# A change to a kernel

A Trainium2 kernel in raw Bass. Each change is traced through the code before it is run; then its result is given, and at the end why.

## The inputs

The reference program's inputs, by name, type and shape:

~~~text
L0_attn_X: float32 [4, 512, 512]
L0_attn_ln_w: float32 [512]
L0_attn_ln_b: float32 [512]
L0_attn_W_in: float32 [512, 1536]
L0_attn_W_out: float32 [512, 512]
L0_ffn_gate_w: float32 [512, 64]
L0_ffn_bias: float32 [64]
L0_ffn_w_gate: float32 [64, 512, 192]
L0_ffn_w_up: float32 [64, 512, 192]
L0_ffn_w_down: float32 [64, 192, 512]
L0_ffn_ws_gate: float32 [512, 192]
L0_ffn_ws_up: float32 [512, 192]
L0_ffn_ws_down: float32 [192, 512]
~~~

## The kernel

This version passes the check below. Parts that the changes do not touch are left out, as marked.

~~~python
from contextlib import ExitStack
import concourse.bass as bass
import numpy as np
from concourse import mybir
F32 = mybir.dt.float32
F32R = mybir.dt.float32r
U32 = mybir.dt.uint32
ALU = mybir.AluOpType
ACT = mybir.ActivationFunctionType
AX = mybir.AxisListType.X
D = 512
T = 2048
NT = 16
B = 4
S = 512
NH = 16
DH = 32
E = 64
K = 6
F = 192
FH = 96
CAP = 96
NG = 8
KG = 4
ROW = D + E
EPS = 1e-5
BIG = 3.0e38
KB = 1024
NR, NB = 6, 6
NU = 4 * B
R_MASK, R_V8, R_GT, R_EQ, R_KEY = 14, 15, 16, 20, 21
R_GTT, R_REST, R_SEL, R_SELW, R_WTS = 1, 2, 3, 4, 5
NP = 8
C_ID, C_LM, C_IE, C_TK, C_N = 0, 128, 192, 256, 272
def shape_constants():
    c = np.zeros((128, C_N), np.float32)
    p = np.arange(128)
    c[:, C_ID:C_ID + 128] = np.eye(128)
    g = np.arange(NG)
    c[:, C_LM:C_LM + 64] = (g[None, :] < g[:, None]).astype(np.float32).reshape(1, 64)
    c[:, C_IE:C_IE + 64] = np.arange(E)[None, :]
    c[:, C_TK:C_TK + 16] = T - (np.arange(NT)[None, :] * 128 + p[:, None])
    rot = DH // 2
    inv = (np.float32(1.0) / np.float32(10000.0) ** (np.arange(0, rot, 2, dtype=np.float32) / np.float32(rot))).astype(np.float32)
    ang = np.repeat((np.arange(S, dtype=np.float32)[:, None] * inv[None, :]).astype(np.float32), 2, axis=-1)
    r = np.zeros((DH, 2, S), np.float32)
    r[:, 0, :] = 1.0
    r[:rot, 0, :] = np.cos(ang).T
    r[:rot, 1, :] = np.sin(ang).T * np.where(np.arange(rot) % 2 == 0, -1.0, 1.0)[:, None]
    return c, (np.tile(r, (4, 1, 1)) * np.sqrt(1.0 / np.sqrt(DH))).astype(np.float32)
def loaded(f, x, n):
    q, r = x // 2, x // 2 % NR
    times = (E // 2 - 1 - r) // NR + 1
    return 16 * n * (times * f.n + q // NR + 1)
def macaron_kernel(nc, X_in, ln_w, ln_b, W_in, W_out, gate_w, bias, w_gate, w_up, w_down,
                   ws_gate, ws_up, ws_down, consts, rope, out):
    x_rows = X_in.rearrange("b s d -> (b s) d")
    o_rows = out.rearrange("b s d -> (b s) d")
    with ExitStack() as ctx:
        base = 16 * 1024 + 128
        names = {}
        def at(name, off, shape, dt=F32):
            names[name] = names.get(name, 0) + 1
            return nc.alloc_sbuf_tensor_at(f"{name}_{names[name]}", shape, dt, offset=base + off)
        def sem(name):
            return ctx.enter_context(nc.semaphore(name))
        X = at("X", 0, [128, NT, D])
# ... lines 68 to 72 left out
        ps = [ctx.enter_context(nc.psum_tensor(f"ps{i}", [128, 2, 512], F32)) for i in range(4)]
        def bank(i):
            return ps[i // 2][:, i % 2, :]
# ... lines 76 to 80 left out
        ya_d, yb_d, yc_d = [nc.dram_tensor(n, [T, D], F32, kind="Internal").ap() for n in ("ya_d", "yb_d", "yc_d")]
        wp_d = nc.dram_tensor("wp_d", [128, 2, 4, 3 * D], F32, kind="Internal").ap()
        AW = 156 * KB
# ... lines 84 to 87 left out
        AT = 35 * KB
        St = [at("St", AT + 16 * KB * j, [98, 2, 4, S], F32R) for j in range(3)]
        xT = [at("xT", AT + 48 * KB + 8 * KB * j, [128, 4, S], F32R) for j in range(2)]
        V = [at("V", AT + 64 * KB + 8 * KB * j, [128, 4, D]) for j in range(2)]
        PT = [at("PT", AT + 80 * KB + 2 * KB * j, [128, S]) for j in range(NP)]
        Y1 = at("Y1", AT + 16 * KB, [128, NT, D])
        HL = at("HL", AT + 104 * KB, [128, 4, S], F32R)
# ... lines 95 to 98 left out
        ZH = [at("ZH", o + 8 * KB + 2 * KB * j, [128, D]) for j in range(2)]
# ... lines 100 to 107 left out
        OP, NM = [at("sm", o + 608 + 64 * j, [128, NT]) for j in range(2)]
        VEa, SQa, TMa = [at("sm", AW + 48 * KB + 128 * j, [128, 2, NT]) for j in range(3)]
        def hi(k):
            return HL[:, 1 + k, :]
        def lo(k):
            return HL[:, 3 * k, :].bitcast(F32)
# ... lines 114 to 127 left out
        w_hi, w_lo = sem("w_hi"), sem("w_lo")
        s_gu = [sem(f"s_gu{r}") for r in range(NR)]
        s_dn = [sem(f"s_dn{r}") for r in range(NR)]
        s_xn = [sem(f"s_xn{r}") for r in range(8)]
        s_buf = [[sem(f"s_buf{n}_{r}") for r in range(NB)] for n in range(2)]
        s_w, s_y = sem("s_w"), sem("s_y")
        s_out = [sem(f"s_out{r}") for r in range(2)]
        s_ys = [sem(f"s_ys{r}") for r in range(4)]
        s_all = sem("s_all")
        f_bs, f_mv, f_ve, f_ln, f_sq, f_rs, f_xn, f_tr, f_xT, f_lg = [sem("f_" + x) for x in (
            "bs", "mv", "ve", "ln", "sq", "rs", "xn", "tr", "xT", "lg")]
        f_up, f_si, f_hs, f_dn, f_shc = [sem("f_" + x) for x in ("up", "si", "hs", "dn", "shc")]
        f_sc, f_step, f_pst, f_kT, f_dens, f_cnd, f_fst, f_fT, f_tokd = [sem("f_" + x) for x in (
            "sc", "step", "pst", "kT", "dens", "cnd", "fst", "fT", "tokd")]
        f_bT, f_bTs, f_gt, f_gu, f_sg, f_h, f_d, f_ev = [sem("f_" + x) for x in ("bT", "bTs", "gt", "gu", "sg", "h", "d", "ev")]
        class Ffn:
            def __init__(f, n, y, ring_at, gw_at, ws_at, A1, A2):
                f.n, f.y = n, y
                f.ring = [(at("gu", g * KB, [128, 4, 4, F]), at("wd", d * KB, [128, 3, D])) for g, d in ring_at]
                f.gw = at("gw", gw_at * KB, [128, 4, E])
                f.wsgu = at("wsgu", ws_at * KB, [128, 2, 4, F])
                f.wsd = at("wsd", (ws_at + 6) * KB, [128, 2, D])
                A1, A2 = A1 * KB, A2 * KB
                f.xnT = at("xnT", A1, [128, 4, T])
                f.XN = at("XN", A1 + 32 * KB, [128, 4, D])
                f.xn = [f.XN[:, j, :] for j in range(4)]
                if n == 0:
                    XM = at("XM", A2 + 20 * KB, [128, 4, D])
                    f.xn += [XM[:, j, :] for j in range(4)]
                f.buf = [at("buf", A1 + j * 2304, [CAP, ROW]) for j in range(NB)]
                o = A1 + NB * 2304
                f.bufT = [at("bufT", o + j * 1536, [128, 4, CAP]) for j in range(4)]
                o += 4 * 1536
                f.sg = [at("sg", o + j * 1152, [128, 3 * CAP]) for j in range(2)]
                o += 2 * 1152
                f.h = [at("h", o + j * 1152, [128, 3 * CAP]) for j in range(2)]
                o += 2 * 1152
                f.osb = [at("osb", o + j * 2048, [CAP, D]) for j in range(4)]
                assert o + 4 * 2048 <= A1 + 32 * KB
                f.R = [at(f"R{j}", A2 + 4 * KB * j, [128, NT, E]) for j in range(7)]
                f.keyT = at("keyT", A2 + 32 * KB, [128, T // 2])
                f.sgs = at("sgs", A2 + 36 * KB, [128, 2, S])
                f.hTs = [at("hTs", A2 + 40 * KB, [128, 2, S]), at("hTs", A2 + 4 * KB, [128, 2, S])]
                f.ups = [(2, 3, 6), (4, 5, 7), (2, 3, 6), (2, 3, 6)]
                A3 = A2 + 44 * KB
                A4 = 207 * KB - 256
                f.BS = at("BS", A4, [128, NT, 6])
                f.MV = at("MV", A4 + 384, [128, NT, 2])
                f.VE, f.SQ, f.RS, f.TM = [at("sm", A4 + 512 + 64 * j, [128, NT]) for j in range(4)]
                f.V8 = at("V8", A3 + 768, [128, NT, 8])
                f.I8 = at("I8", A3 + 1280, [128, NT, 8], U32)
                f.i6 = at("i6", A3 + 2304, [128, NT])
                f.den = at("den", A3 + 2368, [128, NT])
                f.lst = at("lst", A3 + 2432, [128, CAP])
                f.cand = at("cand", A3 + 2816, [E, CAP])
                f.first = at("first", A3 + 3584, [E, CAP])
                f.tok = at("tok", A3 + 3968, [CAP, E], U32)
                f.tokf = at("tokf", A3 + 4224, [CAP, E])
                f.gt = at("gt", A3 + 4480, [CAP, 8])
                assert A3 + 4512 <= A4
                f.xn_d = nc.dram_tensor(f"xn_d{n}", [T, ROW], F32, kind="Internal").ap()
                f.roots = [(0, 4), (4, 8), (8, 12), (12, 16)] if n == 0 else [(0, 12), (12, 15), (15, 16)]
            def rooted(f, i):
                return 20 * f.n + 5 * (1 + [lo <= i < hi for lo, hi in f.roots].index(True))
        f1 = Ffn(0, (ya_d, yb_d), [(g, g + 12) for g in (46, 64, 82, 100, 0, 166)], 35, 36, 118, 158)
        f2 = Ffn(1, (o_rows, yc_d), [(36, 48), (107, 119), (125, 137), (143, 18), (0, 12), (165, 177)], 66, 56, 67, 157)
        def stored(e, f, i):
            n = len(f.xn)
            e.wait_ge(s_xn[i % n], 32 * f.n + 16 * (i // n + 1))
        def scattered(e, f, x):
            e.wait_ge(s_out[x % 2], 16 * (E // 2 * f.n + x // 2 + 1))
        has = {}
        turned = []
        def turn(e, who, empty, value):
            has[who] = (len(turned) + 1) % 2
            if len(turned) >= 2:
                e.wait_ge(*turned[-2])
            turned.append((empty, value))
            return bank(has[who])
        def pe_tile(e, f, i):
            e.wait_ge(f_xn, 16 * f.n + i + 1)
            if f.n == 0 and i == 0:
                e.wait_ge(s_c, 32)
            bk = turn(e, (f.n, "xT", i), f_xT, 16 * f.n + i + 1)
            for c in range(4):
                t = e.transpose(bk[:, 128 * c:128 * c + 128], f.xn[i % len(f.xn)][:, 128 * c:128 * c + 128], ident)
            t.then_inc(f_tr, 1)
        def pe_logits(e, f, i):
            e.wait_ge(f_xT, 16 * f.n + i + 1)
            if i == 0:
                e.wait_ge(s_gw, 16 * (f.n + 1))
            for c in range(4):
                t = e.matmul(bank(4 + i // 8)[:, 64 * (i % 8):64 * (i % 8) + 64],
                             f.xnT[:, c, 128 * i:128 * i + 128], f.gw[:, c, :], start=(c == 0), stop=(c == 3))
            if i == NT - 1:
                t.then_inc(f_lg, 1)
        def pe_shared_up(e, f, gq, parts=(0, 1, 2)):
            gate, up, x = f.wsgu[:, 0, :, :], f.wsgu[:, 1, :, :], f.xnT[:, :, S * gq:S * gq + S]
            bg, br, bu = f.ups[gq]
            if bg == 4:
                e.wait_ge(f_sc, f.n + 1)
            elif gq:
                e.wait_ge(f_hs, 4 * f.n + f.ups[:gq].count(f.ups[gq]) + (gq == 3))
            e.wait_ge(s_fw, 64 * (f.n + 1))
# ... lines 232 to 244 left out
        def pe_shared_down(e, f, gq, js=range(4)):
            for j in js:
                i = 4 * gq + j
                if i >= 2:
                    e.wait_ge(f_shc, 16 * f.n + i - 1)
                else:
                    e.wait_ge(f_xT, 16 * f.n + NT)
                e.wait_ge(f_hs, 4 * f.n + gq + 1)
                h = f.hTs[gq % 2]
                e.matmul(bank(i % 2), h[:, 0, 128 * j:128 * j + 128], f.wsd[:, 0, :], start=True, stop=False)
                e.matmul(bank(i % 2), h[0:64, 1, 128 * j:128 * j + 128], f.wsd[0:64, 1, :], start=False, stop=True).then_inc(f_dn, 1)
        def pe_keys(e, f):
            P1 = f.R[2][:, :, :].rearrange("p i e -> p (i e)")
            e.wait_ge(f_step, 21 * f.n + R_KEY)
            e.wait_ge(f_hs, 4 * f.n + 2)
            for i in range(8):
                t = e.transpose(bank(4 + i // 4)[:, 128 * (i % 4):128 * (i % 4) + 128], P1[:, 128 * i:128 * i + 128], ident)
            t.then_inc(f_kT, 1)
        def pe_first(e, f):
            e.wait_ge(f_fst, f.n + 1)
            e.transpose(bank(4)[0:CAP, 0:E], f.first[:, :], cst[0:E, C_ID:C_ID + E]).then_inc(f_fT, 1)
        def pe_route(e, f):
            pe_shared_up(e, f, 0, (2,) if f.n else (1, 2))
            pe_shared_up(e, f, 1)
            pe_shared_up(e, f, 2)
            pe_keys(e, f)
            pe_shared_down(e, f, 0)
            pe_shared_down(e, f, 1)
            pe_shared_up(e, f, 3)
            pe_shared_down(e, f, 2)
            pe_shared_down(e, f, 3, (0,))
            pe_first(e, f)
            pe_shared_down(e, f, 3, (1, 2, 3))
        def pe_turned(e, f, x):
            e.wait_ge(s_buf[f.n][x % NB], 16 * (x // NB + 1))
            if x >= 2:
                e.wait_ge(f_bTs, 64 * f.n + x - 1)
            else:
                e.wait_ge(f_shc, 16 * f.n + NT)
            for c in range(4):
                t = e.transpose(bank(x % 2)[:, CAP * c:CAP * c + CAP], f.buf[x % NB][:, 128 * c:128 * c + 128],
                                cst[0:CAP, C_ID:C_ID + CAP])
            t.then_inc(f_bT, 1)
        def pe_gate_up(e, f, q):
            gu = f.ring[q % NR][0]
            e.wait_ge(f_bTs, 64 * f.n + 2 * q + 2)
            e.wait_ge(s_gu[q % NR], loaded(f, 2 * q, 2))
            if q >= 2:
                e.wait_ge(f_h, 32 * f.n + q - 1)
# ... lines 294 to 304 left out
        def pe_down(e, f, q):
            wd = f.ring[q % NR][1]
            e.wait_ge(f_h, 32 * f.n + q + 1)
            e.wait_ge(s_dn[q % NR], loaded(f, 2 * q, 1))
            if q:
                e.wait_ge(f_ev, 64 * f.n + 2 * q)
            else:
                e.wait_ge(f_tokd, 2 * f.n + 2)
# ... lines 313 to 319 left out
        def pe_experts(e, f):
            for st in range(E // 2 + 2):
                if st < E // 2:
                    for x in (2 * st, 2 * st + 1):
                        pe_turned(e, f, x)
                if 0 <= st - 1 < E // 2:
                    pe_gate_up(e, f, st - 1)
                if st >= 2:
                    pe_down(e, f, st - 2)
        parts = ((0, 0), (0, 1), (1, 0))
        def pe_atile(e, i):
            e.wait_ge(a_zh, i + 1)
            bk = turn(e, ("xF", i), a_xF, i + 1)
            for c in range(4):
                t = e.transpose(bk[:, 128 * c:128 * c + 128], ZH[i % 2][:, c:D:4], ident)
            t.then_inc(a_tt, 1)
# ... lines 336 to 361 left out
        def pe_scores(e, u, j):
            d, hl, qt = St[u % 3], j // 4, j % 4
            n = 16 * u + j
            if qt == 0:
                e.wait_ge(s_st[u % 3][hl], 48 * (u // 3 + 1))
            if n >= 3:
                e.wait_ge(a_den, n - 2)
            e.matmul(bank((4, 5, 7)[n % 3]), d[0:96, 0, hl, 128 * qt:128 * qt + 128], d[0:96, 1, hl, :],
                     start=True, stop=True).then_inc(a_sc, 1)
        def pe_rows(e, u):
            e.wait_ge(a_lse, u + 1)
            bk = turn(e, ("mh", u), a_mhl, u + 1)
            for qt in range(4):
                t = e.transpose(bk[0:4, 128 * qt:128 * qt + 128], Ls[:, qt, :], ident)
            t.then_inc(a_rows, 1)
        def pe_expo(e, u, j):
            d, hl, kt = St[u % 3], j % 4, j // 4
            n = 16 * u + j
            if j == 0:
                for h in range(4):
                    e.wait_ge(s_st[u % 3][h], 48 * (u // 3 + 1))
                e.wait_ge(s_m[u % 3], 32 * (u // 3 + 1))
                e.wait_ge(a_ones, min(u, 2) + 1)
            if n >= 2:
                e.wait_ge(a_exp, n - 1)
            e.matmul(bank(2 + j % 2), d[0:98, 1, hl, 128 * kt:128 * kt + 128], d[0:98, 0, hl, :],
                     start=True, stop=True).then_inc(a_ST, 1)
        def pe_weigh(e, u, kt):
            b = u // 4
            e.wait_ge(a_V, 4 * b + kt + 1)
            if kt == 0 and u:
                e.wait_ge(a_dr, u)
            for hl in range(4):
                n = 16 * u + 4 * kt + hl
                h = 4 * (u % 4) + hl
                e.wait_ge(a_exp, n + 1)
                t = e.matmul(bank(6)[32 * hl:32 * hl + 32, :], V[b % 2][:, kt, DH * h:DH * h + DH], PT[n % NP][:, :],
                             start=(kt == 0), stop=(kt == 3), tile_position=(0, 32 * hl), skip_group_check=True)
            t.then_inc(a_pv, 1)
# ... lines 401 to 413 left out
        S_AT, T_AT, H_AT = (5, 8), (6, 10), (7, 9, 11, 13)
        FIRST, SECOND = (7, 8, 9), (11, 12, 13)
        MOMENTS = {6: (0, 1), 7: (2, 3), 10: (4, 5), 11: (6, 7), 14: (8, 9, 10, 11)}
        SPREADS, NORMS, ROOTS = ((-2, 12), (1, 2), (4, 2)), ((-2, 13), (1, 3), (4, 3)), ((-1, 2), (1, 5), (4, 5))
        STATS = {0: 8, 3: 12}
        def new_tiles(u):
            return (4, 5) if u == -1 else (u + 6,) if 0 <= u and u + 6 < NT else ()
        def new_halves(u):
            return u + 3 if u > 0 and u % 4 == 1 and u + 3 < NT else None
        def new_values(u):
            v = u + 2 if u > 0 and u % 4 == 2 else u + 3 if u > 0 and u % 4 == 3 else None
            return v if v is not None and v < NT else None
        def result_of(u, h):
            return u - 4 - u % 4 + 2 * (u % 4) + h if 4 <= u < NU and u % 4 < 2 else None
        def scores_at(j):
            return [s for s in range(16) if (j == 0 or s * 13 > 16 * (j - 1)) and s * 13 <= 16 * j]
        filled = []
        def pe_fill(e):
            filled.append(1)
            bk = turn(e, ("fill", len(filled)), a_fill, len(filled))
            e.matmul(bk[:, 0:C_N], ident, cst[:, :], start=True, stop=True).then_inc(a_fill, 1)
        def pe_busy(e, n):
            for _ in range(n):
                e.matmul(bank(2)[:, 0:C_N], ident, cst[:, :], start=True, stop=True)
# ... lines 438 to 498 left out
        def pe_warm(e, n):
            for _ in range(n):
                e.matmul(bank(7), X[:, 0, 0:128], X[:, 0, :], start=True, stop=True)
# ... lines 502 to 532 left out
        def act_root(e, f, k):
            g = slice(*f.roots[k])
            e.wait_ge(f_ve, 4 * f.n + k + 1)
            if f.n == 0:
                e.activation(f.SQ[:, g], f.VE[:, g], ACT.Sqrt).then_inc(f_sq, 1)
                return
            e.activation(f.SQ[:, g], f.VE[:, g], ACT.Ln).then_inc(f_ln, 1)
            e.wait_ge(f_ln, k + 1)
            e.activation(f.SQ[:, g], f.SQ[:, g], ACT.Exp, scale=0.5).then_inc(f_sq, 1)
        def act_tile(e, f, i):
            e.wait_ge(f_tr, 16 * f.n + i + 1)
            if f.n and i == 0:
                e.wait_ge(a_ST, 16 * (NU - 1))
                e.wait_ge(a_Vmm, NT)
                e.wait_ge(a_P, 2 * NU)
            e.copy(f.xnT[:, :, 128 * i:128 * i + 128],
                   bank(has[f.n, "xT", i]).rearrange("p (c t) -> p c t", c=4)).then_inc(f_xT, 1)
        def act_shared_silu(e, f, gq):
            e.wait_ge(f_up, 4 * f.n + gq + 1)
            if gq:
                e.wait_ge(f_hs, 4 * f.n + gq)
            e.activation(f.sgs[:, :, :], ps[f.ups[gq][0] // 2][:, :, :], ACT.Silu).then_inc(f_si, 1)
        def act_shared_down(e, f, gq, js=range(4)):
            for j in js:
                i = 4 * gq + j
                e.wait_ge(f_dn, 16 * f.n + i + 1)
                if i < 4:
                    stored(e, f, NT - len(f.xn) + i)
                else:
                    e.wait_ge(s_ys[i % 4], 64 * f.n + 16 * (i // 4))
                e.activation(f.XN[:, i % 4, :], bank(i % 2), ACT.Copy, scale=0.5).then_inc(f_shc, 1)
                e.wait_ge(f_shc, 16 * f.n + i + 1)
                e.dma_start(f.y[1][128 * i:128 * i + 128, :], f.XN[:, i % 4, :]).then_inc(s_ys[i % 4], 16)
        def act_cast(e, c):
            e.wait_ge(s_wf[c], 16)
            e.copy(wh[c][:, :], wf[c][:, :].bitcast(F32)).then_inc(w_hi, 1)
        def act_route(e, f):
            SC, W = f.R[0][:, :, :], f.R[5][:, :, :]
# ... lines 571 to 585 left out
        def act_experts(e, f):
            for st in range(E // 2 + 1):
                if st < E // 2:
                    for x in (2 * st, 2 * st + 1):
                        e.wait_ge(f_bT, 64 * f.n + x + 1)
                        if st >= 2:
                            e.wait_ge(f_gu, 64 * f.n + 2 * (st - 2) + 2)
                        e.copy(f.bufT[x % 4][:, :, :], bank(x % 2)[:, 0:4 * CAP].rearrange("p (c t) -> p c t", c=4)).then_inc(f_bTs, 1)
                        if x >= 8:
                            e.wait_ge(f_ev, 64 * f.n + x - 7)
                        e.copy(f.gt[:, x % 8:x % 8 + 1], f.buf[x % NB][:, D + x:D + x + 1]).then_inc(f_gt, 1)
                q = st - 1
                if q >= 0:
                    e.wait_ge(f_gu, 64 * f.n + 2 * q + 1)
                    if q >= 2:
                        e.wait_ge(f_h, 32 * f.n + q - 1)
                    e.activation(f.sg[q % 2][:, :], ps[1 + q % 2 * 2][:, 0, 0:3 * CAP], ACT.Silu).then_inc(f_sg, 1)
        def act_stats(e, k):
            g = slice(4 * k, 4 * k + 4)
            e.wait_ge(a_ve, 2 * k + 2)
            if k == 0:
                e.activation(SQa[:, :, g], VEa[:, :, g], ACT.Sqrt).then_inc(a_sq, 1)
                return
            e.activation(SQa[:, :, g], VEa[:, :, g], ACT.Ln).then_inc(a_ln, 1)
            e.wait_ge(a_ln, k)
            e.activation(SQa[:, :, g], SQa[:, :, g], ACT.Exp, scale=0.5).then_inc(a_sq, 1)
        def act_atile(e, i):
            e.wait_ge(a_tt, i + 1)
            if i == 0:
                e.wait_ge(s_ln, 32)
            if i >= 4:
                e.wait_ge(a_xT, i - 3)
            for c in range(4):
                t = e.activation(xF[i % 4][:, c, :], bank(has["xF", i])[:, 128 * c:128 * c + 128], ACT.Identity,
                                 bias=lnb[:, c:c + 1], scale=lnw[:, c:c + 1])
            t.then_inc(a_xF, 1)
        def act_split(e, u, k):
            e.wait_ge(a_qk, 2 * u + k + 1)
            if k == 0 and u:
                for h in range(4):
                    e.wait_ge(s_st[(u - 1) % 3][h], 48 * ((u - 1) // 3 + 1))
            e.copy(hi(k), lo(k)).then_inc(a_hi, 1)
        def act_scores(e, u, j):
            hl, qt = j // 4, j % 4
            n = 16 * u + j
            bk = bank((4, 5, 7)[n % 3])
            e.wait_ge(a_max, n + 1)
            e.activation(bk, bk, ACT.Exp, bias=Mx[:, qt, hl:hl + 1], accum_out=Dn[:, qt, hl:hl + 1]).then_inc(a_den, 1)
        def act_log(e, u):
            e.wait_ge(a_den, 16 * u + 16)
            if u:
                e.wait_ge(a_lse, u)
            e.activation(Ln[:, :, :], Dn[:, :, :], ACT.Ln).then_inc(a_log, 1)
        def act_expo(e, u, j):
            n = 16 * u + j
            e.wait_ge(a_ST, n + 1)
            if n >= NP:
                e.wait_ge(a_pv, (n - NP) // 4 + 1)
            e.activation(PT[n % NP][:, :], bank(2 + j % 2), ACT.Exp).then_inc(a_exp, 1)
        def fill(e, u):
            e.wait_ge(a_mhl, u + 1)
            if u >= 3:
                e.wait_ge(a_ST, 16 * (u - 2))
            for j in range(2):
                e.dma_start(St[u % 3][96 + j:97 + j, 0, :, :].bitcast(F32), mh[:, j, :].bitcast(F32)).then_inc(s_m[u % 3], 16)
        def stack(e, u, hs=range(4)):
            e.wait_ge(a_lo, 2 * u + 2)
            if u >= 3:
                e.wait_ge(a_ST, 16 * (u - 2))
            for j in hs:
                for s_, x in enumerate((slice(1, 3), slice(1, 4, 2), slice(0, 3, 2))):
                    e.dma_start(St[u % 3][32 * s_:32 * s_ + 32, :, j, :].bitcast(F32),
                                HL[32 * j:32 * j + 32, x, :].bitcast(F32)).then_inc(s_st[u % 3][j], 16)
# ... lines 659 to 714 left out
        def newton(e, VE, SQ, RS, TM, sq, at_sq, rs, k):
            e.wait_ge(sq, at_sq)
            e.reciprocal(RS, SQ).then_inc(rs, 1)
            e.wait_ge(rs, k + 1)
            e.tensor_tensor(TM, RS, RS, ALU.mult).then_inc(rs, 1)
            e.wait_ge(rs, k + 2)
            e.tensor_tensor(TM, TM, VE, ALU.mult).then_inc(rs, 1)
            e.wait_ge(rs, k + 3)
            e.tensor_scalar(TM, TM, -0.5, 1.5, ALU.mult, ALU.add).then_inc(rs, 1)
            e.wait_ge(rs, k + 4)
            e.tensor_tensor(RS, RS, TM, ALU.mult).then_inc(rs, 1)
        def dve_moments(e, f, i):
            if f.n == 0:
                if i % 4 == 0:
                    e.wait_ge(s_x[i // 4], 16)
            else:
                e.wait_ge(a_x2, i + 1)
            e.bn_stats(f.BS[:, i, :], X[:, i, :]).then_inc(f_bs, 1)
            e.wait_ge(f_bs, 16 * f.n + i + 1)
            e.bn_aggr(f.MV[:, i, :], f.BS[:, i, :]).then_inc(f_mv, 1)
        def dve_spread(e, f, k):
            lo_, hi_ = f.roots[k]
            g = slice(lo_, hi_)
            e.wait_ge(f_mv, 16 * f.n + hi_)
            e.tensor_scalar(f.VE[:, g], f.MV[:, g, 1], EPS, None, ALU.add).then_inc(f_ve, 1)
        def dve_root(e, f, k, spread=True):
            g = slice(*f.roots[k])
            if spread:
                dve_spread(e, f, k)
            newton(e, f.VE[:, g], f.SQ[:, g], f.RS[:, g], f.TM[:, g], f_sq, 4 * f.n + k + 1, f_rs, 20 * f.n + 5 * k)
        def dve_tile(e, f, i):
            e.wait_ge(f_rs, f.rooted(i))
            n = len(f.xn)
            if i >= n:
                e.wait_ge(f_xT, 16 * f.n + i - n + 1)
                stored(e, f, i - n)
            e.tensor_scalar(f.xn[i % n].rearrange("p (c q) -> p c q", c=4), X[:, i, :].rearrange("p (q c) -> p c q", c=4),
                            f.MV[:, i, 0:1], f.RS[:, i:i + 1], ALU.subtract, ALU.mult).then_inc(f_xn, 1)
        def dve_shared_mul(e, f, gq):
            e.wait_ge(f_si, 4 * f.n + gq + 1)
            if gq == 1:
                e.wait_ge(f_step, 21 * f.n + R_MASK)
            if gq >= 2:
                e.wait_ge(f_dn, 16 * f.n + 4 * (gq - 1))
            bg, br, bu = f.ups[gq]
            e.tensor_tensor(f.hTs[gq % 2][:, 0, :], f.sgs[:, 0, :], bank(bu), ALU.mult)
            e.tensor_tensor(f.hTs[gq % 2][0:64, 1, :], f.sgs[0:64, 1, :], bank(br)[64:128, :], ALU.mult).then_inc(f_hs, 1)
        def dve_rest(e, c):
            e.wait_ge(w_hi, c + 1)
            e.tensor_tensor(wf[c][:, :], wf[c][:, :].bitcast(F32), wh[c][:, :].bitcast(F32), ALU.subtract).then_inc(w_lo, 1)
        def dve_route(e, f):
            SC, SB, P1, P2, SEL, W, P3 = [r[:, :, :] for r in f.R]
            def flat(ap):
                return ap.rearrange("p i e -> p (i e)")
            def grp(ap):
                return ap.rearrange("p i (g j) -> p (i g) j", j=8)
            def bE(ap):
                return ap.unsqueeze(2).to_broadcast([128, NT, E])
            def cE(o):
                return cst[:, o:o + 64].unsqueeze(1).to_broadcast([128, NT, E])
            def part(ap, o, m, j):
                return flat(ap)[:, o:o + m * j].rearrange("p (m j) -> p m j", j=j)
            if not f.n:
# ... lines 778 to 780 left out
            e.wait_ge(f_sc, f.n + 1)
            e.tensor_tensor(SB, SC, biasb[:, :].unsqueeze(1).to_broadcast([128, NT, E]), ALU.add).then_inc(f_step, 1)
            s8 = grp(SB)
            h1, l1 = part(P1, 0, 128, 4), part(P1, 512, 128, 4)
# ... lines 785 to 801 left out
            e.wait_ge(f_step, 21 * f.n + 6)
            e.tensor_tensor(gsum, h3, l3, ALU.add).then_inc(f_step, 1)
            G3 = gsum.rearrange("p (i g) -> p i g", g=NG)
            ga = G3.unsqueeze(2).to_broadcast([128, NT, NG, NG])
            gb = G3.unsqueeze(3).to_broadcast([128, NT, NG, NG])
            def r4(ap):
                return ap.rearrange("p i (g j) -> p i g j", j=NG)
            e.wait_ge(f_step, 21 * f.n + 7)
# ... lines 810 to 813 left out
            e.wait_ge(f_step, 21 * f.n + 9)
            e.tensor_tensor(P1, P1, P2, ALU.add).then_inc(f_step, 1)
            e.wait_ge(f_step, 21 * f.n + 10)
            e.tensor_reduce(rank, grp(P1), AX, ALU.add).then_inc(f_step, 1)
            dve_shared_mul(e, f, 0)
            e.wait_ge(f_step, 21 * f.n + 11)
            e.tensor_scalar(msk, rank, float(KG), None, ALU.is_lt).then_inc(f_step, 1)
            e.wait_ge(f_step, 21 * f.n + 12)
            e.tensor_scalar(neg, msk, BIG, -BIG, ALU.mult, ALU.add).then_inc(f_step, 1)
            e.wait_ge(f_step, 21 * f.n + 13)
            e.tensor_tensor(grp(P1), s8, neg.unsqueeze(2).to_broadcast([128, 128, 8]), ALU.add).then_inc(f_step, 1)
            e.wait_ge(f_step, 21 * f.n + R_MASK)
            for i in range(NT):
# ... lines 827 to 842 left out
            e.wait_ge(f_pst, 5 * f.n + R_REST)
            e.scalar_tensor_tensor(out=P1, in0=P2, scalar=float(T), in1=W, op0=ALU.mult, op1=ALU.add).then_inc(f_step, 1)
            if not f.n:
                dve_rest(e, 3)
            e.wait_ge(f_kT, f.n + 1)
            src = ps[2][:, :, :].rearrange("p a b -> p (a b)")
            for r in range(CAP // 8):
                if r:
                    e.wait_ge(f_cnd, 24 * f.n + 2 * r)
                e.max(f.lst[:, 8 * r:8 * r + 8], src).then_inc(f_cnd, 1)
                if r < CAP // 8 - 1:
                    e.wait_ge(f_cnd, 24 * f.n + 2 * r + 1)
                    e.match_replace(f.keyT[:, :], f.lst[:, 8 * r:8 * r + 8], src, 0.0).then_inc(f_cnd, 1)
                src = f.keyT[:, :]
                if r == 3:
                    e.wait_ge(f_pst, 5 * f.n + R_SELW)
                    e.tensor_reduce(f.den[:, :], P2, AX, ALU.add).then_inc(f_dens, 1)
                    e.wait_ge(f_dens, 3 * f.n + 1)
                    e.reciprocal(f.den[:, :], f.den[:, :]).then_inc(f_dens, 1)
                    e.wait_ge(f_dens, 3 * f.n + 2)
                    e.tensor_scalar(f.den[:, :], f.den[:, :], 1.25, None, ALU.mult).then_inc(f_dens, 1)
                if r == 2:
                    dve_shared_mul(e, f, 2)
                if r == 10:
                    dve_shared_mul(e, f, 3)
            e.wait_ge(f_cnd, 24 * f.n + 23)
            e.tensor_copy(f.cand[:, :], f.lst[E:128, ::-1]).then_inc(f_cnd, 1)
            e.wait_ge(f_cnd, 24 * f.n + 24)
            e.tensor_tensor(f.first[:, :], f.lst[0:E, :], f.cand[:, :], ALU.max).then_inc(f_fst, 1)
            e.wait_ge(f_fT, f.n + 1)
            e.tensor_scalar(f.tokf[:, :], bank(4)[0:CAP, 0:E], float(T), float(T), ALU.is_gt, ALU.mult).then_inc(f_tokd, 1)
            e.wait_ge(f_tokd, 2 * f.n + 1)
            e.scalar_tensor_tensor(out=f.tok[:, :], in0=f.tokf[:, :], scalar=float(T), in1=bank(4)[0:CAP, 0:E],
                                   op0=ALU.add, op1=ALU.subtract).then_inc(f_tokd, 1)
        def dve_experts(e, f):
            for q in range(E // 2 + 1):
                if q < E // 2:
                    if q >= 2:
                        e.wait_ge(f_d, 64 * f.n + 2 * (q - 2) + 2)
                    e.wait_ge(f_gu, 64 * f.n + 2 * q + 2)
                    e.wait_ge(f_sg, 32 * f.n + q + 1)
                    e.tensor_tensor(f.h[q % 2][:, :], f.sg[q % 2][:, :], ps[1 + q % 2 * 2][:, 1, 0:3 * CAP], ALU.mult).then_inc(f_h, 1)
                if q:
                    for x in (2 * q - 2, 2 * q - 1):
                        e.wait_ge(f_d, 64 * f.n + x + 1)
                        e.wait_ge(f_gt, 64 * f.n + x + 1)
                        if x >= 4:
                            scattered(e, f, x - 4)
                        e.tensor_scalar(f.osb[x % 4][:, :], bank(4 + x % 2)[0:CAP, :], f.gt[:, x % 8:x % 8 + 1],
                                        None, ALU.mult).then_inc(f_ev, 1)
        def dve_stat(e, i):
            if i < 4:
                e.wait_ge(s_y0[i], 32)
                e.tensor_tensor(X[:, i, :], X[:, i, :], Y1[:, i, :], ALU.add).then_inc(a_add, 1)
            else:
                e.wait_ge(a_mv, i - 3)
            e.wait_ge(a_add, i + 1)
            e.bn_stats(BSa[:, i % 4, :], X[:, i, :]).then_inc(a_bs, 1)
            e.wait_ge(a_bs, i + 1)
            e.bn_aggr(MVa[:, i, :], BSa[:, i % 4, :]).then_inc(a_mv, 1)
        def dve_spreads(e, k):
            g = slice(4 * k, 4 * k + 4)
            e.wait_ge(a_mv, 4 * k + 4)
            e.tensor_scalar(VEa[:, 0, g], MVa[:, g, 1], EPS, None, ALU.add).then_inc(a_ve, 1)
            e.tensor_scalar(VEa[:, 1, g], MVa[:, g, 1], 1.0 + EPS, EPS * EPS, ALU.mult, ALU.add).then_inc(a_ve, 1)
        def dve_norms(e, k):
            g = slice(4 * k, 4 * k + 4)
            newton(e, VEa[:, :, g], SQa[:, :, g], RSa[:, :, g], TMa[:, :, g], a_sq, k + 1, a_rs, 5 * k)
            e.wait_ge(a_rs, 5 * k + 5)
            e.tensor_scalar(OP[:, g], RSa[:, 0, g], 1.0, None, ALU.add).then_inc(a_stat, 1)
            e.scalar_tensor_tensor(out=NM[:, g], in0=MVa[:, g, 0], scalar=-1.0, in1=RSa[:, 0, g],
                                   op0=ALU.mult, op1=ALU.mult).then_inc(a_stat, 1)
        def dve_center(e, i):
            e.wait_ge(a_stat, 2 * (i // 4) + 2)
            if i >= 2:
                e.wait_ge(a_tt, i - 1)
            e.tensor_scalar(ZH[i % 2][:, :], X[:, i, :], MVa[:, i, 0:1], RSa[:, 1, i:i + 1], ALU.subtract, ALU.mult).then_inc(a_zh, 1)
        def dve_halve(e, i):
            b, cols = i // 4, slice(128 * (i % 4), 128 * (i % 4) + 128)
            if b and i % 4 == 0:
                e.wait_ge(a_P, 8 * b)
                e.wait_ge(a_Vmm, 4 * b)
            e.wait_ge(a_xF, i + 1)
            e.tensor_copy(xT[0][:, :, cols], xF[i % 4][:, :, :]).then_inc(a_xh, 1)
            e.wait_ge(a_xh, i + 1)
            e.tensor_tensor(xT[1][:, :, cols], xF[i % 4][:, :, :], xT[0][:, :, cols].bitcast(F32), ALU.subtract).then_inc(a_xT, 1)
        def dve_value(e, i):
            b, j = i // 4, i % 4
            e.wait_ge(a_Vmm, i + 1)
            if b >= 2 and j == 0:
                e.wait_ge(a_pv, 4 * (4 * b - 5) + 4)
            e.tensor_copy(V[b % 2][:, j, :], bank(has["V", i])).then_inc(a_V, 1)
        def dve_project(e, u, k):
            bk = bank(has["P", u, k])
            e.wait_ge(a_P, 2 * u + k + 1)
            if u:
                e.wait_ge(a_qk, 2 * (u - 1) + k + 1)
            e.stream_shuffle(t2[:, k, :], bk, [i ^ 1 for i in range(32)]).then_inc(a_shuf, 1)
            if u == 0 and k == 0:
                e.wait_ge(s_rp, 16)
            if u and k == 0:
                for h in range(4):
                    e.wait_ge(s_st[(u - 1) % 3][h], 48 * ((u - 1) // 3 + 1))
            e.tensor_tensor(lo(k), bk, rp[:, 0, :], ALU.mult).then_inc(a_cos, 1)
        def rotate(e, u, k):
            e.wait_ge(a_shuf, 2 * u + k + 1)
            e.tensor_tensor(t2[:, k, :], t2[:, k, :], rp[:, 1, :], ALU.mult).then_inc(a_rot, 1)
            e.wait_ge(a_rot, 2 * u + k + 1)
            e.wait_ge(a_cos, 2 * u + k + 1)
            e.tensor_tensor(lo(k), lo(k), t2[:, k, :], ALU.add).then_inc(a_qk, 1)
        def rest(e, u, k):
            e.wait_ge(a_hi, 2 * u + k + 1)
            e.tensor_tensor(HL[:, 3 * k, :], lo(k), hi(k).bitcast(F32), ALU.subtract).then_inc(a_lo, 1)
        def dve_scores(e, u, j):
            hl, qt = j // 4, j % 4
            n = 16 * u + j
            e.wait_ge(a_sc, n + 1)
            if j == 0 and u:
                e.wait_ge(a_lse, u)
                e.wait_ge(a_den, 16 * u)
            e.tensor_reduce(Mx[:, qt, hl:hl + 1], bank((4, 5, 7)[n % 3]), AX, ALU.max, negate=True).then_inc(a_max, 1)
        def dve_lse(e, u):
            e.wait_ge(a_log, u + 1)
            if u:
                e.wait_ge(a_rows, u)
            e.tensor_tensor(Ls[:, :, :], Mx[:, :, :], Ln[:, :, :], ALU.subtract).then_inc(a_lse, 1)
        def dve_drain(e, u):
            e.wait_ge(a_pv, 4 * u + 4)
            if u >= 5:
                e.wait_ge(a_O, 4 * ((u - 5) // 4 + 1))
            e.tensor_copy(cT[u % 5][:, :], bank(6)).then_inc(a_dr, 1)
        def dve_rows(e, u):
            e.wait_ge(a_rows, u + 1)
            if u:
                e.wait_ge(s_m[(u - 1) % 3], 32 * ((u - 1) // 3 + 1))
            e.tensor_copy(mh[:, 0, :], bank(has["mh", u])[0:4, :]).then_inc(a_mhh, 1)
            e.wait_ge(a_mhh, u + 1)
            e.tensor_tensor(mh[:, 1, :], bank(has["mh", u])[0:4, :], mh[:, 0, :].bitcast(F32), ALU.subtract).then_inc(a_mhl, 1)
        def dve_result(e, i):
            e.wait_ge(a_O, i + 1)
            if i % 4 == 0:
                e.wait_ge(a_xz, max(i + 4, 8))
            e.tensor_tensor(X[:, i, :], X[:, i, :], bank(has["x2", i]), ALU.add).then_inc(a_x2, 1)
        def dve_attention(e):
            for i in range(4):
# ... lines 988 to 996 left out
            for u in range(-2, NU + 1):
                now, nxt, far, back = 0 <= u < NU, 0 <= u + 1 < NU, 0 <= u + 2 < NU, 0 <= u - 1 < NU
                new, val = new_tiles(u), new_values(u)
                for j in range(16):
# ... lines 1001 to 1037 left out
                    if j == 3:
                        for i in MOMENTS.get(u, ()):
                            dve_moments(e, f2, i)
                    if val is not None and j in (10, 14):
                        dve_value(e, val + (10, 14).index(j))
                    if j in (10, 14) and result_of(u, (10, 14).index(j)) is not None:
                        dve_result(e, result_of(u, (10, 14).index(j)))
                    if j + 1 in T_AT[:len(new)]:
                        dve_center(e, new[T_AT.index(j + 1)])
                    if new_halves(u) is not None and j in H_AT:
                        dve_halve(e, new_halves(u) + H_AT.index(j))
                    if u == NU and j in (8, 10, 12, 14):
# ... lines 1050 to 1055 left out
        def dve(e):
# ... lines 1057 to 1066 left out
            for r in range(2):
                scattered(e, f1, E - 2 + r)
            dve_attention(e)
            dve_root(e, f2, 2)
            dve_tile(e, f2, 15)
            dve_route(e, f2)
            dve_experts(e, f2)
        def gather(e, f, x):
            if x >= NB:
                e.wait_ge(f_bT, 64 * f.n + x - NB + 1)
                e.wait_ge(f_gt, 64 * f.n + x - NB + 1)
            elif x == 0:
                e.wait_ge(f_tokd, 2 * f.n + 2)
                e.wait_ge(s_w, 16 * f.n + 16)
                e.wait_ge(f_up, 4 * f.n + 4)
                for i in range(NT - len(f.xn), NT):
                    stored(e, f, i)
            e.indirect_dma_start(out=f.buf[x % NB][:, :], out_offset=None, in_=f.xn_d,
                                 in_offset=bass.IndirectOffsetOnAxis(ap=f.tok[:, x:x + 1], axis=0),
                                 bounds_check=T - 1, oob_is_err=True).then_inc(s_buf[f.n][x % NB], 16)
        def pool_route(e, f):
            SC, SB, P1, P2, SEL, W, P3 = [r[:, :, :] for r in f.R]
            tk = cst[:, C_TK:C_TK + 16].unsqueeze(2).to_broadcast([128, NT, E])
            e.wait_ge(f_step, 21 * f.n + R_GT)
            e.tensor_scalar(W, P3, float(T), None, ALU.mult).then_inc(f_pst, 1)
            e.wait_ge(f_pst, 5 * f.n + R_GTT)
            e.tensor_tensor(W, W, tk, ALU.add).then_inc(f_pst, 1)
            e.wait_ge(f_step, 21 * f.n + R_EQ)
            e.tensor_tensor(SEL, P2, P3, ALU.add).then_inc(f_pst, 1)
            e.wait_ge(f_pst, 5 * f.n + R_SEL)
            e.wait_ge(f_step, 21 * f.n + R_KEY)
            e.tensor_tensor(P2, SC, SEL, ALU.mult).then_inc(f_pst, 1)
            e.wait_ge(f_dens, 3 * f.n + 3)
            e.tensor_tensor(W, P2, f.den[:, :].unsqueeze(2).to_broadcast([128, NT, E]), ALU.mult).then_inc(f_pst, 1)
            for x in range(NB):
                gather(e, f, x)
        def pool_experts(e, f):
            for st in range(E + 4):
                if st + NB < E:
                    gather(e, f, st + NB)
                x = st - 4
                if x < 0:
                    continue
                e.wait_ge(f_ev, 64 * f.n + x + 1)
                if x >= 2:
                    scattered(e, f, x - 2)
                elif x == 1:
                    for r in range(4):
                        e.wait_ge(s_ys[r], 64 * f.n + 64)
                else:
                    e.wait_ge(s_y, 64 * f.n + 64)
                e.indirect_dma_start(out=f.y[x % 2], out_offset=bass.IndirectOffsetOnAxis(ap=f.tok[:, x:x + 1], axis=0),
                                     in_=f.osb[x % 4][:, :], in_offset=None, bounds_check=T - 1, oob_is_err=True,
                                     compute_op=ALU.add).then_inc(s_out[x % 2], 16)
        def pool_residual(e, i):
            e.wait_ge(a_zh, i + 1)
            e.tensor_scalar(X[:, i, :], X[:, i, :], OP[:, i:i + 1], NM[:, i:i + 1], ALU.mult, ALU.add).then_inc(a_xz, 1)
        def pool_add(e, i):
            if i % 4 == 0:
                e.wait_ge(s_yx[i // 4], 32)
            e.tensor_tensor(X[:, i, :], X[:, i, :], Y1[:, i, :], ALU.add).then_inc(a_add, 1)
        def pool_attention(e):
            e.memset(St[0][96:98, 1, :, :].bitcast(F32), 1.0).then_inc(a_ones, 1)
            e.wait_ge(a_ones, 1)
            e.wait_ge(a_xT, 4)
            for i in range(4, 8):
                pool_add(e, i)
            e.wait_ge(a_add, 8)
            e.memset(St[1][96:98, 1, :, :].bitcast(F32), 1.0).then_inc(a_ones, 1)
            e.wait_ge(a_ones, 2)
            for u in range(-2, NU + 1):
                far = 0 <= u + 2 < NU
                new = new_tiles(u)
                for j in range(16):
                    if far and j in (3, 6) and u > -2:
                        rotate(e, u + 2, (3, 6).index(j))
                    if far and j in S_AT and u > -2:
                        rest(e, u + 2, S_AT.index(j))
                    if u == -1 and j == 10:
                        for i in range(8, NT):
                            pool_add(e, i)
                        e.wait_ge(a_add, NT)
                        e.memset(St[2][96:98, 1, :, :].bitcast(F32), 1.0).then_inc(a_ones, 1)
                        e.wait_ge(a_ones, 3)
# ... lines 1151 to 1155 left out
        def pool(e):
            pool_route(e, f1)
            pool_experts(e, f1)
            for r in range(2):
                scattered(e, f1, E - 2 + r)
            pool_attention(e)
            pool_route(e, f2)
            pool_experts(e, f2)
            for r in range(2):
                scattered(e, f2, E - 2 + r)
            for i in range(NT):
                e.dma_start(o_rows[128 * i:128 * i + 128, :], yc_d[128 * i:128 * i + 128, :], accum_op=ALU.add,
                            max_dma_last_dim=4096).then_inc(s_all, 16)
            e.wait_ge(s_all, 16 * NT)
        def load(e, f, q):
            gu, wd = f.ring[q % NR]
            x = slice(2 * q, 2 * q + 2)
            e.dma_start(gu[:, 0::2, :, :], w_gate[x].rearrange("x (p c) f -> p x c f", c=4)).then_inc(s_gu[q % NR], 16)
            e.dma_start(gu[:, 1::2, :, :], w_up[x].rearrange("x (p c) f -> p x c f", c=4)).then_inc(s_gu[q % NR], 16)
            e.dma_start(wd[:, :, :], w_down[x].rearrange("x (p j) h -> (x p) j h", j=3)).then_inc(s_dn[q % NR], 16)
        def keep(e, f, g):
            e.dma_start(f.y[0][512 * g:512 * g + 512, :].rearrange("(i p) d -> p i d", p=128), X[:, 4 * g:4 * g + 4, :]).then_inc(s_y, 16)
        def load_router(e, f):
            e.dma_start(f.gw[:, :, :], gate_w.rearrange("(p c) n -> p c n", c=4)).then_inc(s_gw, 16)
        def load_shared(e, f):
            e.dma_start(f.wsgu[:, 0, :, :], ws_gate.rearrange("(p c) n -> p c n", c=4)).then_inc(s_fw, 16)
            e.dma_start(f.wsgu[:, 1, :, :], ws_up.rearrange("(p c) n -> p c n", c=4)).then_inc(s_fw, 16)
            e.dma_start(f.wsd[:, 0, :], ws_down[0:128, :]).then_inc(s_fw, 16)
            e.dma_start(f.wsd[0:64, 1, :], ws_down[128:F, :]).then_inc(s_fw, 16)
        def store_xn(e, f, i):
            e.wait_ge(f_xn, 16 * f.n + i + 1)
            e.dma_start(f.xn_d[128 * i:128 * i + 128, 0:D], f.xn[i % len(f.xn)]).then_inc(s_xn[i % len(f.xn)], 16)
        def sp_experts(e, f):
            e.wait_ge(f_kT, f.n + 1)
            e.wait_ge(s_w, 16 * f.n + 16)
            load(e, f, NR - 1)
            for q in range(NR, E // 2):
                e.wait_ge(f_d, 64 * f.n + 2 * (q - NR) + 2)
                load(e, f, q)
        def store_part(e, c):
            e.wait_ge(w_lo, c + 1)
            for a, src in enumerate((wh[c], wf[c])):
                e.dma_start(wp_d[:, a, c, :], src[:, :].bitcast(F32)).then_inc(s_wd, 16)
        def fetch(e, u):
            for k in range(2):
                o = D * k + 128 * (u % 4)
                e.dma_start(wqk[:, :, :, k, :].bitcast(F32).rearrange("p a c n -> p (a c) n"),
                            wp_d[:, :, :, o:o + 128].rearrange("p a c n -> p (a c) n")).then_inc(s_wqk, 16)
        def again(e, g):
            for y, x in ((ya_d, X), (yb_d, Y1)):
                e.dma_start(x[:, 4 * g:4 * g + 4, :], y[512 * g:512 * g + 512, :].rearrange("(i p) d -> p i d", p=128)).then_inc(s_yx[g], 16)
# ... lines 1207 to 1242 left out
        def sp(e):
# ... lines 1244 to 1261 left out
            store_part(e, 3)
            e.wait_ge(s_y, 64)
            load(e, f1, 4)
            e.wait_ge(s_wd, 16 * 8)
# ... lines 1266 to 1273 left out
            for q in range(3):
                load(e, f2, q)
            e.wait_ge(s_y, 128)
            for q in (3, 4):
                load(e, f2, q)
# ... lines 1279 to 1285 left out
_INS = ["L0_attn_X", "L0_attn_ln_w", "L0_attn_ln_b", "L0_attn_W_in", "L0_attn_W_out", "L0_ffn_gate_w", "L0_ffn_bias",
        "L0_ffn_w_gate", "L0_ffn_w_up", "L0_ffn_w_down", "L0_ffn_ws_gate", "L0_ffn_ws_up", "L0_ffn_ws_down"]
def kernel(**inputs):
# ... lines 1289 to 1294 left out
    for n, a in given.items():
        arrays["in_" + n] = a
        args.append(nc.dram_tensor("in_" + n, a.shape, mybir.dt.from_np(a.dtype), kind="ExternalInput").ap())
    args.append(nc.dram_tensor("out_0", (B, S, D), F32, kind="ExternalOutput").ap())
# ... lines 1299 to 1302 left out
~~~

## The check

Each version is built for the chip and then run in the instruction-level simulator with its race detector on. The run must end, and the outputs must be finite and agree with the reference within bounds. A version can fail by a data race, a semaphore race, a deadlock, NaN or inf, wrong values, a read of memory that it has not written, or a refusal by the build. The simulator fills memory that was never written with NaN and refuses most reads of bytes that still belong to an earlier tile.

## Change 1, to the kernel above

~~~diff
--- before.py
+++ after.py
@@ -26,7 +26,7 @@
 EPS = 1e-5
 BIG = 3.0e38
 KB = 1024
-NR, NB = 6, 6
+NR, NB, NO = 6, 6, 8
 NU = 4 * B
 R_MASK, R_V8, R_GT, R_EQ, R_KEY = 14, 15, 16, 20, 21
 R_GTT, R_REST, R_SEL, R_SELW, R_WTS = 1, 2, 3, 4, 5
@@ -162,8 +162,9 @@
                 o += 2 * 1152
                 f.h = [at("h", o + j * 1152, [128, 3 * CAP]) for j in range(2)]
                 o += 2 * 1152
+                assert o + 4 * 2048 <= A1 + 32 * KB
                 f.osb = [at("osb", o + j * 2048, [CAP, D]) for j in range(4)]
-                assert o + 4 * 2048 <= A1 + 32 * KB
+                f.osb += [at("osb", A1 + 32 * KB + j * 2048, [CAP, D]) for j in range(NO - 4)]
                 f.R = [at(f"R{j}", A2 + 4 * KB * j, [128, NT, E]) for j in range(7)]
                 f.keyT = at("keyT", A2 + 32 * KB, [128, T // 2])
                 f.sgs = at("sgs", A2 + 36 * KB, [128, 2, S])
@@ -886,9 +887,9 @@
                     for x in (2 * q - 2, 2 * q - 1):
                         e.wait_ge(f_d, 64 * f.n + x + 1)
                         e.wait_ge(f_gt, 64 * f.n + x + 1)
-                        if x >= 4:
-                            scattered(e, f, x - 4)
-                        e.tensor_scalar(f.osb[x % 4][:, :], bank(4 + x % 2)[0:CAP, :], f.gt[:, x % 8:x % 8 + 1],
+                        if x >= NO:
+                            scattered(e, f, x - NO)
+                        e.tensor_scalar(f.osb[x % NO][:, :], bank(4 + x % 2)[0:CAP, :], f.gt[:, x % 8:x % 8 + 1],
                                         None, ALU.mult).then_inc(f_ev, 1)
         def dve_stat(e, i):
             if i < 4:
@@ -1100,24 +1101,26 @@
             e.tensor_tensor(W, P2, f.den[:, :].unsqueeze(2).to_broadcast([128, NT, E]), ALU.mult).then_inc(f_pst, 1)
             for x in range(NB):
                 gather(e, f, x)
+        def scatter(e, f, x):
+            e.wait_ge(f_ev, 64 * f.n + x + 1)
+            if x >= 2:
+                scattered(e, f, x - 2)
+            elif x == 1:
+                for r in range(4):
+                    e.wait_ge(s_ys[r], 64 * f.n + 64)
+            else:
+                e.wait_ge(s_y, 64 * f.n + 64)
+            e.indirect_dma_start(out=f.y[x % 2], out_offset=bass.IndirectOffsetOnAxis(ap=f.tok[:, x:x + 1], axis=0),
+                                 in_=f.osb[x % NO][:, :], in_offset=None, bounds_check=T - 1, oob_is_err=True,
+                                 compute_op=ALU.add).then_inc(s_out[x % 2], 16)
         def pool_experts(e, f):
-            for st in range(E + 4):
-                if st + NB < E:
-                    gather(e, f, st + NB)
-                x = st - 4
-                if x < 0:
-                    continue
-                e.wait_ge(f_ev, 64 * f.n + x + 1)
-                if x >= 2:
-                    scattered(e, f, x - 2)
-                elif x == 1:
-                    for r in range(4):
-                        e.wait_ge(s_ys[r], 64 * f.n + 64)
-                else:
-                    e.wait_ge(s_y, 64 * f.n + 64)
-                e.indirect_dma_start(out=f.y[x % 2], out_offset=bass.IndirectOffsetOnAxis(ap=f.tok[:, x:x + 1], axis=0),
-                                     in_=f.osb[x % 4][:, :], in_offset=None, bounds_check=T - 1, oob_is_err=True,
-                                     compute_op=ALU.add).then_inc(s_out[x % 2], 16)
+            for st in range(E // 2 + 2):
+                for x in (2 * st + NB, 2 * st + NB + 1):
+                    if x < E:
+                        gather(e, f, x)
+                if st >= 2:
+                    for x in (2 * st - 4, 2 * st - 3):
+                        scatter(e, f, x)
         def pool_residual(e, i):
             e.wait_ge(a_zh, i + 1)
             e.tensor_scalar(X[:, i, :], X[:, i, :], OP[:, i:i + 1], NM[:, i:i + 1], ALU.mult, ALU.add).then_inc(a_xz, 1)
~~~

### Trace

**Step 1. The diff, hunk by hunk.**
- Constants: `NO = 8` is added; `NR` and `NB` stay at 6.
- `Ffn.__init__`: `osb` grows from 4 to 8 slots. Slots 4..7 sit at `A1 + 32 * KB + j * 2048`, 2 KiB each. The assert moves up and keeps its content.
- `dve_experts`: the slot becomes `x % NO`. The guard becomes `if x >= NO: scattered(e, f, x - NO)`, where it was `x >= 4` and `x - 4`.
- `scatter` is split out with the same waits and source `f.osb[x % NO]`.
- `pool_experts`: gathers and scatters are issued in pairs over `range(E // 2 + 2)`, touching `s_buf`, `s_out`, `f_ev`, `s_y` and `s_ys`.

**Step 2. Addresses of the new slots.** For `f1`, `A1` = 118 KB, so slots 4..7 cover 150..158 KB (relative to `base`). `A2` is 158 KB, so `R[0]` is not touched. For `f2`, `A1` = 67 KB, so they cover 99..107 KB, and the ring entry at 107 KB starts just after them. The old slots keep their place: o = 6·2304 + 4·1536 + 2·1152 + 2·1152 = 24576, plus 8192 = 32768, exactly 32 KB, so the assert holds. The new range is, byte for byte, `f.XN = at("XN", A1 + 32 * KB, [128, 4, D])`: 4 slots of 512 fp32 = 2048 bytes. `osb[4 + j]` is partitions 0..95 of `XN[:, j, :]`. The file overlaps tiles at fixed offsets everywhere, `buf` over `xnT` for one, so the overlap only needs ordering. The operands stay legal: VectorE reads PSUM and writes fp32 SBUF, and the DMA reads SBUF.

**Step 3. Loop bounds and coverage in Pool.** `pool_route` gathers 0..5. st=0 gathers 6, 7; st=1 gathers 8, 9; st=2 gathers 10, 11, then scatters 0, 1; st=3 gathers 12, 13, then scatters 2, 3. At st=28, `2 * st + NB` = 62, so 62 and 63 are gathered. At st=33, the last trip, scatters 62 and 63 go out. Each expert appears once.

**Step 4. Can the new order hang?** Before scatter 0, Pool has to pass gather 11, which waits for `f_bT` ≥ 6 and `f_gt` ≥ 6. PE turns experts 4 and 5 at its st=2, before `pe_down(0)`, and ACT copies their gates without needing an evacuation (`x >= 8` is false). PE st=3 needs gathers 6 and 7, issued at Pool st=0. In a middle trip, st=10, gather 27 waits for `f_bT` ≥ 22, i.e. expert 21 turned; scatter 16 then wants `f_ev` ≥ 17. PE turns 20 and 21 at st=10, then reaches `pe_down(8)` for experts 16 and 17. No cycle appears. DVE at x=24 wants scatter 16, which needs gathers up to 27; PE has turned 28 and 29 before `pe_down(12)`, so those gathers are already behind Pool.

**Step 5. Reuse of a slot by a later expert.** DVE writes `osb[0]` for x=8 after `scattered(e, f, 0)`: `s_out[0]` ≥ 16 in f1. At x=9 it asks for `s_out[1]` ≥ 16. At x=63, `scattered(55)` asks for 16·28 on `s_out[1]`. Each scatter waits for the one two earlier, so only one DMA per semaphore is in flight and the increments cannot mix. Slot reuse is closed from x=8 on.

**Step 6. `gt` slots.** ACT overwrites `gt[:, x % 8]` after `f_ev` ≥ x−7, meaning expert x−8 is evacuated. DVE alone reads `gt`, before that increment. Nothing changed there.

**Step 7. Who used `XN` last before the first write to `osb[4]`?** In `act_shared_down`, i = 12..15 write `XN[:, i % 4, :]` and then issue `e.dma_start(f.y[1][...], f.XN[:, i % 4, :]).then_inc(s_ys[i % 4], 16)`. These four DMAs read all 128 partitions of slots 0..3. For i=12 the earlier wait is `s_ys[0]` ≥ 48 (f1), which covers the store of i=8 only. The last stores bring `s_ys` to 64. Which printed line waits for 64? Only `scatter` at x == 1, on Pool.

**Step 8. What does DVE wait for at x=4?** `f_d` ≥ 5 and `f_gt` ≥ 5; `x >= NO` is false, so there is no `s_out` wait. Does `f_d` carry Pool's wait? `pe_down(2)` runs at PE st=4, after `pe_turned(8)` and `pe_turned(9)`. Those need gathers 8 and 9, which Pool issues at st=1, before it has waited for any `s_ys`. For x=6 and 7, `pe_down(3)` at st=5 follows turns of 10 and 11; Pool issues these gathers at st=2, still ahead of scatter 1. Gather 12 is the first after it, needed only at PE st=6, for experts 8 and 9. So none of x=4..7 inherits the wait.

**Step 9. Other chains into x=4..7.** `f_shc` ≥ 16, awaited in `pe_turned` for x < 2, orders the ACT write of `XN`, but it fires when the activation ends, before the store is issued. `f_gt` comes from ACT after that issue; the Trainium skill's DMA page says that only the full semaphore count shows that a DMA has finished, and issue is not completion. `f_ev` ≥ 4 in `pe_down(2)` comes from DVE itself, with x=0..3 having no scatter wait. `f_h`, `f_sg` and `f_gu` lead back to PE, ACT and DVE. SP's `load` for q ≥ 6 waits for `f_d`, and `load(NR - 1)` for `f_kT` and `s_w`. Gather 0 waits on `stored`, that is `s_xn`, which covers the `xn_d` stores of this space but not the `y[1]` stores. None of these reaches `s_ys` = 64.

**Step 10. Was it guarded before?** The old slots lay at `o`, above `h` and inside the `xnT` area, and never touched `XN`. The old `scattered(e, f, x - 4)` also gave DVE a link through scatter 1 from x=5. The change removes that link and moves the writes onto `XN`.

**Step 11. Remaining places.** After f1, `scattered(e, f1, E - 2 + r)` on DVE and Pool covers both parities before attention reuses the space. Lines of `act`, `act_route`, `dve`, `sp_attention` and `pe_down` are left out; a wait for the final `s_ys` there is not visible. For f2, the printed end of `dve` goes straight from `dve_route` to `dve_experts`.

**Step 12. Weighing.** The expected failure is the DVE write of `osb[4]` (then 5, 6, 7) against the ACT-issued DMA that still reads `XN[:, 0, :]` for token tile 12. No printed semaphore chain joins them. The stores will usually be long finished, so values would probably survive, but a detector that judges ordering reports it at x=4 of `f1`. The forecast is a data race; an unseen ACT wait is the main way to a pass.

Verdict before the run: it fails with a data race (chance of passing: 12 in 100).

### Result

The version failed with a data race.

~~~text
RaceCondition: Single-core race (core 0)
WRITE(osb_5_145) without proper synchronization with prior op READ(XN_1_125) that updates s_ys0 to 64, but this WRITE only waited on s_ys0 >= 48. The prior op is SDMA packets on HWDGE queue of Activation (qActDynamicHW) engines 0,1,2,3,4,5,6,7,8,9,10,11,12,13,14,15 (#17 on engine 0).
Prior Instruction I-9267 : ACT DMACopy wait:S[f_shc]>=13 out=[dt.float32@yb_d_set+786432:[[512, 128], [1, 512]]] in=[dt.float32@XN_1_125_set:[[2048, 128], [1, 512]]] queue=qActDynamicHW mode=Copy oob_is_err=True cce_op=AluOpType.bypass single_packet=False ant_dge_precooked=True  update:S[s_ys0]+=16
Current Instruction I-12139 : DVE TensorScalarPtr wait:S[f_gt]>=5 out=[dt.float32@osb_5_145_set:[[512, 96], [1, 512]]] in=[dt.float32@ps2_set:[[1024, 96], [1, 512]], dt.float32@gt_1_175_set+4:[[8, 96], [1, 1]]] op0=AluOpType.mult reverse0=False op1=AluOpType.bypass reverse1=False apply_transpose=False is_tensor_scalar_addr=False is_scalar_tensor_tensor=False is_tensor_tensor_scan=False negate_second_output=False  update:S[f_ev]++1
~~~

## Trying a fix

Steps 7 to 9 found this fault: `osb_5` is slot 4, `XN_1` the f1 buffer, and `s_ys0` stands at 48 where the tile 12 store brings 64. DVE needs that full count; slots 5, 6 and 7 need theirs, in both passes.

~~~diff
--- before.py
+++ after.py
@@ -890,4 +890,6 @@
                         if x >= NO:
                             scattered(e, f, x - NO)
+                        elif x >= 4:
+                            e.wait_ge(s_ys[x - 4], 64 * f.n + 64)
                         e.tensor_scalar(f.osb[x % NO][:, :], bank(4 + x % 2)[0:CAP, :], f.gt[:, x % 8:x % 8 + 1],
                                         None, ALU.mult).then_inc(f_ev, 1)
~~~

Each first write to slots 4 to 7 now waits for the last store out of the same `XN` slot. Four stores per slot give 64 in f1 and 128 in f2. ACT issues them during routing, independently of these evacuations, so no cycle should form. Later writes wait for the slot's scatter. The remaining risk is left-out code that prefetches into the `XN` space during the experts, which the first race could hide. A pass is likely. Chance of passing: 85 in 100.

The patched version passed the check.

The patched version passes, with one wait per new slot. The run confirms that nothing else failed behind the first race; it did not test the four slots or the two FFNs one by one, and no chip ran it. The patch cures the fault and keeps all eight slots. It gives up the overlap of the first writes to slots 4 to 7 with a pending store from the same slot.

## Why change 1 failed

The deciding rule comes from the Trainium skill's DMA page: only the full completion count shows that a DMA is done. Before the change, `osb` had no byte in common with `XN`, so its first writes owed nothing to the stores into `f.y[1]`. A chip is exposed too: a late store could send expert rows into `yb_d`. Whether timing ever lets that happen was not run.

The trace in hindsight. The forecast was right. Step 8 decided it, by showing that no turn behind x=4..7 passes Pool's `s_ys` wait; steps 7 and 9 supplied the reader and closed the other chains. The pair named in step 12 is the reported one.

Step 7 has one slip: "covers the store of i=8 only". The value 48 is three increments of 16, so it covers i=0, 4 and 8; the conclusion stands.

Step 11 and the last line of step 12 left open an unseen ACT wait in omitted lines. The first result settles that for `f1` at x=4. The like pairs for slots 5 to 7 and for `f2` were not reported. They are inferred from the printed code, which is the same for each; the left-out lines could hold a wait for them. The patched version orders them in any case.

To carry over. When a buffer ring is widened into another tile's bytes, find the earlier accesses of those bytes that may still be pending, by an engine or by a DMA, and see that a chain of waits leads from the completion of each to the first write of the new slot that overlaps it. Loosening the reuse guard from `x - 4` to `x - NO` can also drop an order that the old wait carried indirectly.
